# A change to a kernel

A Trainium2 kernel in raw Bass. Each change is traced through the code before it is run; then its result is given, and at the end why.

## The inputs

The reference program's inputs, by name, type and shape:

~~~text
x: float32 [32, 64, 256]
ctx_2048: float32 [32, 64, 256]
g_xattn: float32 [1]
g_ffn: float32 [1]
L0_xattn_gamma: float32 []
L0_ffn_router_weight: float32 [16, 256]
L0_ffn_router_bias: float32 [16]
L0_ffn_gate_up_proj: float32 [16, 256, 512]
L0_ffn_gate_up_proj_bias: float32 [16, 512]
L0_ffn_down_proj: float32 [16, 256, 256]
L0_ffn_down_proj_bias: float32 [16, 256]
~~~

## The kernel

This version passes the check below. Parts that the changes do not touch are left out, as marked.

~~~python
from contextlib import ExitStack
import concourse.bass as bass
from concourse import mybir
F32 = mybir.dt.float32
BF16 = mybir.dt.bfloat16
U32 = mybir.dt.uint32
I32 = mybir.dt.int32
ALU = mybir.AluOpType
ACT = mybir.ActivationFunctionType
AX = mybir.AxisListType
IndexOnAxis = bass.IndirectOffsetOnAxis
P = 128
EPS = 1e-5
ALPHA = 1.702
LIMIT = 7.0
HEADS = 8
TOPK = 4
MROW = 96
MB_PARTS = 3
def flamingo_gated_kernel(nc, x, ctx_in, g_xattn, g_ffn, gamma, router_w, router_b,
                          gate_up, gate_up_b, down, down_b, out):
    NB, CH, L = x.shape
    DH = CH // HEADS
    E, H, F2 = gate_up.shape
    D = F2 // 2
    TOK = NB * CH
    NT = TOK // P
    PAIRS = 2 * HEADS
    HC = H // P
    SCALE = float(DH) ** -0.5
    NPROD = 6
    STK = NPROD * DH
    REGION = P + TOK
    ROWS = E * REGION + P
    YSLOTS = 12
    PW = H + E
    MT = TOK * TOPK // P + E
    MWORDS = MT // 4 + 1
    SKIP = 2 * TOK * TOPK
    assert (P, L, MT % 4) == (2 * CH, H, 0)
    x_rows = x.rearrange("b c l -> (b c) l")
    ctx_rows = ctx_in.rearrange("b c l -> (b c) l")
    out_rows = out.rearrange("b c l -> (b c) l")
    stacks = nc.dram_tensor("stacks", [NT, 2 * NPROD, P, L], BF16, kind="Internal").ap()
    att_raw = nc.dram_tensor("att_raw", [NB * 2, P, L], F32, kind="Internal").ap()
    rden_dram = nc.dram_tensor("rden_dram", [NB * HEADS, L], F32, kind="Internal").ap()
    xd = nc.dram_tensor("xd", [ROWS, PW], F32, kind="Internal").ap()
    yd = nc.dram_tensor("yd", [TOPK * TOK, H], F32, kind="Internal").ap()
    with ExitStack() as stack:
        def sb(name, shape, dt):
            return stack.enter_context(nc.sbuf_tensor(name, shape, dt))
        def sem(name):
            return stack.enter_context(nc.semaphore(name))
        bank = [stack.enter_context(nc.psum_tensor(f"bank{i}", [P, 512], F32)) for i in range(8)]
        S1, ST = bank[0:2], bank[2:4]
        PV, MVB, HB, RB = bank[4:8]
        GU, XTB, ATB, YB = bank[0:2], bank[2], bank[3], bank[4:6]
        wgu = sb("wgu", [P, E, HC, F2], F32)
        wdn = sb("wdn", [P, E, HC, H], F32)
        xs = sb("xs", [P, NT, L], F32)
# ... lines 61 to 63 left out
        stk = area[:, 4096:12288].bitcast(BF16).rearrange("p (s two j l) -> p s two j l", s=4, two=2, j=HEADS)
# ... lines 65 to 68 left out
        vt = work[:, 4096:5120].rearrange("p (s c j v) -> p s c j v", s=2, c=2, j=PAIRS)
# ... lines 70 to 105 left out
        zpay = sb("zpay", [P, PW], F32)
        wr = sb("wr", [P, HC, E], F32)
# ... lines 108 to 118 left out
        seen = sb("seen", [P, 2, E], BF16)
# ... lines 120 to 123 left out
        gates = sb("gates", [P, 3], F32)
        minus_half = sb("minus_half", [P, 1], F32)
        ident = sb("ident", [P, P], F32)
        identb = sb("identb", [P, P], BF16)
        before = sb("before", [P, P], BF16)
        ones = sb("ones", [P, P], BF16)
        iota_i = work[:, 0:3 * TOPK * E].bitcast(I32).rearrange("p (n k e) -> p n k e", n=3, k=TOPK)
        iota_f = sb("iota_f", [P, 3, TOPK, E], F32)
        e_iota, k_base, e_region = iota_f[:, 0], iota_f[:, 1], iota_f[:, 2, 0]
        tok_i = sb("tok_i", [P, NT], I32)
        tok_f = sb("tok_f", [P, NT], F32)
# ... lines 135 to 137 left out
        cnt, tiles_of, ends, begins, base, started, done, held = (sb(n, [P, E], F32) for n in
            ("cnt", "tiles_of", "ends", "begins", "base", "started", "done", "held"))
# ... lines 140 to 145 left out
        tab_word = sb("tab_word", [1, MWORDS], I32)
        idxc = sb("idxc", [P, 4], U32)
        names = """passed x_in small_in w_in bias_in consts gates_ready wr_T wr_ready
            stats1 var1 var2 rstd1 q_ready k1_ready q1_ready kr_ready rem_ready k2_ready q2_ready split_ready stats1_link
            scores scores_T max_ready exp_ready pv_ready mpart_ready mpart_link m_T m_T_copied
            v_T v_T_copied o_copied rden_ready x1_ready x1_link stats2 stats2_link rstd2 h_ready h_T
            h_T_copied logits route_link route1 ranks route2 scattered counts table_link tile_rows_ready tile_rows_T table_ready stacks_set zpay_set late_link late_consts
            x_T x_T_copied gu_ready act_T act_T_copied y_ready y_copied biased gate_ready sig_ready act_link
            act_ready dest_ready wts_link wts_ready exp_w fin_ready rd_out zero_in x_in_late setup_link sum_link pow_link""".split()
        S = {n: sem(n) for n in names}
        parts_out = [sem(f"parts_out{i}") for i in range(2)]
        stk_in = [sem(f"stk_in{i}") for i in range(4)]
        mrow_in = [sem(f"mrow_in{i}") for i in range(4)]
        cs_in = [sem(f"cs_in{i}") for i in range(2)]
        cv_in = [sem(f"cv_in{i}") for i in range(2)]
# ... lines 161 to 165 left out
        y_out = [sem(f"y_out{i}") for i in range(4)]
        yk_in = [sem(f"yk_in{i}") for i in range(YSLOTS)]
        fin_out = sem("fin_out")
        class Step:
            def __init__(self, half, odd):
                self.half, self.odd, self.loop = half, odd, not isinstance(half, int)
            def on(self, lag):
                return self.loop or 0 <= 2 * self.half + self.odd - lag < NT
            def tile(self, lag):
                a, odd = divmod(self.odd - lag, 2)
                return 2 * self.half + 2 * a + odd, self.half + a, odd
            def least(self, v, small):
                return self.loop or v >= small
        LAST = NT + 5
        def steps(eng, body):
            for t in range(-2, 6):
                body(Step(t // 2, t % 2))
            with eng.Fori(3, 7) as half:
                body(Step(half, 0))
                body(Step(half, 1))
            for t in range(14, LAST):
                body(Step(t // 2, t % 2))
        def wait(eng, step, s, v):
            if step.least(v, 1):
                eng.wait_ge(s, v)
        def settle(eng):
            eng.sem_inc(S["passed"], 1)
        def chain(eng, s, per, u):
            count = [0]
            def link(ins):
                count[0] += 1
                assert count[0] <= per
                ins.then_inc(s, 1)
                eng.wait_ge(s, u * per + count[0])
            return link
        def chunk_loop(eng, body):
            for i in range(-1, 4):
                body(i // 4, i % 4)
            with eng.Fori(1, MT // 4 - 1) as quarter:
                for r in range(4):
                    body(quarter, r)
            for i in range(MT - 4, MT + 2):
                body(i // 4, i % 4)
        def etile(quarter, r, lag):
            a, slot = divmod(r - lag, 4)
            i = 4 * quarter + 4 * a + slot
            return i, quarter + a, slot, (not isinstance(i, int)) or 0 <= i < MT
        def tile_rows(rows, u):
            return rows[bass.ds(P * u, P)].rearrange("(a d) l -> d a l", d=DH)
        def experts_of(eng, quarter):
            held_word = eng.value_load(tab_word[0:1, bass.ds(quarter, 1)], min_val=0, max_val=2 ** 24 - 1)
            return lambda k: (held_word >> (4 * (k + 2))) & (E - 1)
        block = stack.enter_context(nc.Block())
        @block.sync
        def _(sp):
            for t in range(2):
                sp.dma_start(xs[:, t], tile_rows(x_rows, t)).then_inc(S["x_in"], 16)
            sp.dma_start(cs[:, 0], tile_rows(ctx_rows, 0)).then_inc(cs_in[0], 16)
            sp.dma_start(gates[:, 0:1], g_xattn.rearrange("(a b) -> a b", a=1).to_broadcast([P, 1])).then_inc(S["small_in"], 16)
            sp.dma_start(gates[:, 1:2], g_ffn.rearrange("(a b) -> a b", a=1).to_broadcast([P, 1])).then_inc(S["small_in"], 16)
            sp.dma_start(gates[:, 2:3], gamma.to_broadcast([P, 1])).then_inc(S["small_in"], 16)
            sp.dma_start(br[:], router_b.rearrange("(a e) -> a e", a=1).to_broadcast([P, E])).then_inc(S["small_in"], 16)
            sp.dma_start(wr_nat[:], router_w).then_inc(S["small_in"], 16)
            def stack_read(s, u, uh, r, b):
                sp.wait_ge(parts_out[r], 48 * (uh + 1))
                settle(sp)
                wait(sp, s, S["scores_T"], PAIRS * (u - 2) + HEADS * (b + 1))
                settle(sp)
                src = stacks[bass.ds(u, 1)].rearrange("o (two i) (d a) l -> (o i d) two a l", two=2, a=PAIRS)
                slot = 2 * r + b
                sp.dma_start(stk[0:STK, slot], src[:, :, HEADS * b:HEADS * (b + 1)]).then_inc(stk_in[slot], 16)
            def bias_load(to, rows, four):
                some = slice(4 * four, 4 * four + 4)
                sp.dma_start(to[:, some], rows[some].unsqueeze(0).to_broadcast([P, 4, rows.shape[1]])).then_inc(S["bias_in"], 16)
            def slot_bias(slot):
                sp.wait_ge(S["scores_T"], HEADS * (2 * NT - 3 + slot))
                bias_load(bias_gu, gate_up_b, slot)
            def body(s):
                t = None if s.loop else 2 * s.half + s.odd
                if s.on(3):
                    u, uh, r = s.tile(3)
                    sp.wait_ge(S["rden_ready"], u + 1)
                    settle(sp)
                    to = rden_dram[bass.ds(16 * u, 16)].rearrange("a (s i) -> (a s) i", s=8)
                    sp.dma_start(to, rden[:, r]).then_inc(S["rd_out"], 16)
                if s.on(0):
                    stack_read(s, *s.tile(0), 1)
                if s.on(-2) and (s.loop or t > -2):
                    u, uh, r = s.tile(-2)
                    wait(sp, s, S["rem_ready"], u - 1)
                    settle(sp)
                    sp.dma_start(cs[:, r], tile_rows(ctx_rows, u)).then_inc(cs_in[r], 16)
                if t == NT:
                    slot_bias(1)
                if s.on(-1):
                    u, uh, r = s.tile(-1)
# ... lines 262 to 272 left out
                if s.on(3):
                    u, uh, r = s.tile(3)
                    sp.wait_ge(S["rd_out"], 16 * (u + 1))
                    settle(sp)
                    wait(sp, s, S["x1_ready"], u)
# ... lines 278 to 280 left out
                if s.on(2):
                    u, uh, r = s.tile(2)
# ... lines 283 to 285 left out
                    wait(sp, s, S["rden_ready"], u - 1)
                    settle(sp)
                    sp.dma_start(den[:, r], src[DH].rearrange("a (s i) -> a s i", s=8)).then_inc(nat_in[r], 16)
                    wait(sp, s, S["x1_ready"], u - 1)
                    settle(sp)
                    sp.dma_start(nat[:, r], src[0:DH]).then_inc(nat_in[r], 16)
                if s.on(-1):
                    if t == -1:
                        sp.wait_ge(S["stacks_set"], 2)
                    stack_read(s, *s.tile(-1), 0)
                if t == NT:
                    bias_load(bias_dn, down_b, 0)
                if t == NT + 1:
                    slot_bias(3)
                if s.on(0):
                    expert = s.tile(0)[0]
                    if s.on(0) and (s.loop or expert > 0):
                        sp.wait_ge(S["m_T_copied"], 2 * expert + 1)
                        settle(sp)
                    sp.dma_start(wgu[:, expert], gate_up[expert].rearrange("(c p) f -> p c f", p=P)).then_inc(S["w_in"], 16)
                if s.on(0):
                    sp.dma_start(wdn[:, expert], down[expert].rearrange("(c p) f -> p c f", p=P)).then_inc(S["w_in"], 16)
                if t in range(4):
                    sp.wait_ge(S["zpay_set"], 1)
                    to = xd[4 * t * REGION:4 * (t + 1) * REGION].rearrange("(e r) f -> r e f", e=4)
                    sp.dma_start(to[0:P], zpay[:].unsqueeze(1).to_broadcast([P, 4, PW])).then_inc(S["zero_in"], 16)
                if t == 4:
                    sp.dma_start(xd[E * REGION:ROWS], zpay[:]).then_inc(S["zero_in"], 16)
                if t == NT - 2:
                    bias_load(bias_dn, down_b, 1)
                if t == NT - 1:
                    bias_load(bias_dn, down_b, 3)
                    slot_bias(0)
                if t == NT:
                    slot_bias(2)
            for t in range(2, NT):
                sp.dma_start(xs[:, t], tile_rows(x_rows, t)).then_inc(S["x_in_late"], 16)
            steps(sp, body)
            sp.wait_ge(S["tile_rows_ready"], 1)
            sp.wait_ge(S["zero_in"], 16 * (E // 4 + 1))
            for r in range(2):
                sp.wait_ge(sc_out[r], 16 * TOPK * NT // 2)
            def expert_loads(quarter, r):
                i, iq, slot, on = etile(quarter, r, -1)
                if on:
                    if not isinstance(iq, int) or iq >= 1:
                        sp.wait_ge(S["x_T"], i - 3)
                        sp.wait_ge(S["dest_ready"], i - 3)
                    row = sp.value_load(tab_row[0:1, bass.ds(i, 1)], min_val=0, max_val=ROWS - P)
                    sp.dma_start(xt[:, slot], xd[bass.ds(row, P)]).then_inc(xt_in[slot], 16)
            chunk_loop(sp, expert_loads)
            for r in range(4):
                sp.wait_ge(y_out[r], 16 * (MT // 4))
            yv = yd.rearrange("(k t p) f -> t p k f", k=TOPK, p=P)
            for u in range(YSLOTS):
                sp.dma_start(yk[:, u], yv[u]).then_inc(yk_in[u], 16)
            for u in range(NT):
                sp.wait_ge(S["fin_ready"], u + 1)
                if u + YSLOTS < NT:
                    sp.dma_start(yk[:, u], yv[u + YSLOTS]).then_inc(yk_in[u], 16)
                sp.dma_start(tile_rows(out_rows, u), xs[:, u]).then_inc(fin_out, 16)
            sp.wait_ge(fin_out, 16 * NT)
        @block.gpsimd
        def _(pool):
            link = chain(pool, S["setup_link"], 12, 0)
            link(nc.gpsimd.memset(zpay[:, 0:H], 0.0))
            nc.gpsimd.memset(zpay[:, H:PW].bitcast(U32), SKIP).then_inc(S["zpay_set"], 1)
            link(nc.gpsimd.memset(ident[:], 0.0))
            link(nc.gpsimd.affine_select(out=ident[:], in_=ident[:], compare_op=ALU.not_equal, fill=1.0, base=0,
                                         pattern=[[-1, P]], channel_multiplier=1))
            link(nc.gpsimd.tensor_copy(identb[:], ident[:]))
            link(nc.gpsimd.memset(ones[:], 1.0))
            link(nc.gpsimd.affine_select(out=before[:], in_=ones[:], compare_op=ALU.is_gt, fill=0.0, base=0,
                                         pattern=[[1, P]], channel_multiplier=-1))
            nc.gpsimd.memset(minus_half[:], -0.5)
            nc.gpsimd.memset(vt[:, :, :, :, DH:2 * DH], 1.0)
            nc.gpsimd.memset(seen[:], 0.0)
            nc.gpsimd.iota(iota_i[:, 0], pattern=[[0, TOPK], [1, E]], base=0, channel_multiplier=0)
            nc.gpsimd.iota(iota_i[:, 1], pattern=[[TOK, TOPK], [0, E]], base=0, channel_multiplier=0)
            nc.gpsimd.iota(iota_i[:, 2], pattern=[[0, TOPK], [REGION, E]], base=P, channel_multiplier=0)
            link(nc.gpsimd.iota(tok_i[:], pattern=[[P, NT]], base=0, channel_multiplier=1))
            nc.gpsimd.tensor_copy(iota_f[:], iota_i[:])
            link(nc.gpsimd.tensor_copy(tok_f[:], tok_i[:]))
            nc.gpsimd.tensor_copy(tok_f[:], tok_f[:]).then_inc(S["consts"], 1)
            def late_consts():
                nc.gpsimd.memset(stk[:, :, 0].bitcast(F32), 0.0).then_inc(S["stacks_set"], 1)
                nc.gpsimd.memset(etab[:], 0.0)
                nc.gpsimd.memset(upto[:], 1.0)
                nc.gpsimd.tensor_scalar(minus_row[:], tok_f[:, 0:1], float(-P), float(-P), ALU.mult, ALU.add)
                nc.gpsimd.tensor_copy(tile_no[:], tok_f[:, 0:1]).then_inc(S["late_link"], 1)
                pool.wait_ge(S["late_link"], 1)
                nc.gpsimd.affine_select(out=upto[:], in_=upto[:], compare_op=ALU.is_ge, fill=0.0, base=0,
                                        pattern=[[1, E], [-1, E]], channel_multiplier=0).then_inc(S["late_consts"], 1)
            def rstd(rs, u, r, got, done):
                pool.wait_ge(got, u + 1)
                settle(pool)
                nc.gpsimd.tensor_tensor(rs[:, r, 1:2], rs[:, r, 0:1], minus_half[:], ALU.pow).then_inc(done, 1)
            def max_parts(s, b):
                n = 2 * s.tile(0)[0] + b
                b = b % 2
                pool.wait_ge(S["max_ready"], HEADS * (n + 1))
                link = chain(pool, S["mpart_link"], 3, n)
                wait(pool, s, S["m_T"], n - 1)
                settle(pool)
                link(nc.gpsimd.tensor_copy(mpart[:, b, 0], mx[:, b]))
                link(nc.gpsimd.tensor_tensor(mrem[:, b], mx[:, b], mpart[:, b, 0], ALU.subtract))
                settle(pool)
                link(nc.gpsimd.tensor_copy(mpart[:, b, 1], mrem[:, b]))
                nc.gpsimd.tensor_tensor(mpart[:, b, 2], mrem[:, b], mpart[:, b, 1], ALU.subtract).then_inc(S["mpart_ready"], 1)
            def scatter_rows(s, choices):
                u, uh, r = s.tile(5)
                pool.wait_ge(S["route2"], u + 1)
                settle(pool)
                for k in choices:
                    nc.gpsimd.indirect_dma_start(out=xd, out_offset=IndexOnAxis(slots[:, r, k:k + 1], 0),
                                                 in_=pay[:, r], in_offset=None).then_inc(sc_out[r], 16)
            def body(s):
                if not s.loop and 2 * s.half + s.odd == -1:
                    late_consts()
                if s.on(1):
                    max_parts(s, -1)
                if s.on(4):
                    u, uh, r = s.tile(4)
                    rstd(rs2, u, r, S["var2"], S["rstd2"])
                if s.on(5):
                    scatter_rows(s, (0,))
                if s.on(-2):
                    u, uh, r = s.tile(-2)
                    pool.wait_ge(S["k1_ready"], u + 1)
                    nc.gpsimd.tensor_tensor(kr[:], cs[:, r], parts[:, r, K1], ALU.subtract).then_inc(S["kr_ready"], 1)
                    rstd(rs1, u, r, S["var1"], S["rstd1"])
                if s.on(0):
                    max_parts(s, 0)
                if s.on(3):
                    u, uh, r = s.tile(3)
                    pool.wait_ge(nat_in[r], 32 * (uh + 1))
                    pool.wait_ge(rdb_in, 16 * (u + 1))
                    link = chain(pool, S["x1_link"], 1, u)
                    link(nc.gpsimd.tensor_tensor(nat[:, r], nat[:, r], rdb[:], ALU.mult))
                    nc.gpsimd.tensor_tensor(xs[:, u], xs[:, u], nat[:, r], ALU.add).then_inc(S["x1_ready"], 1)
                if s.on(-2):
                    u, uh, r = s.tile(-2)
                    pool.wait_ge(S["q1_ready"], u + 1)
                    nc.gpsimd.tensor_tensor(qf[:], qf[:], parts[:, r, Q1], ALU.subtract).then_inc(S["rem_ready"], 1)
                if s.on(5):
                    scatter_rows(s, (1,))
                if s.on(-2):
                    u, uh, r = s.tile(-2)
                    pool.wait_ge(S["k2_ready"], u + 1)
                    nc.gpsimd.tensor_tensor(parts[:, r, K3], kr[:], parts[:, r, K2], ALU.subtract)
                    pool.wait_ge(S["q2_ready"], u + 1)
                    nc.gpsimd.tensor_tensor(parts[:, r, Q3], qf[:], parts[:, r, Q2], ALU.subtract).then_inc(S["split_ready"], 1)
                if s.on(5):
                    scatter_rows(s, (2, 3))
            steps(pool, body)
            def scatter(quarter, r):
                i, iq, slot, on = etile(quarter, r, 2)
                if on:
                    pool.wait_ge(S["y_copied"], i + 1)
                    settle(pool)
                    nc.gpsimd.indirect_dma_start(out=yd, out_offset=IndexOnAxis(idxc[:, slot:slot + 1], 0),
                                                 in_=ysb[:, slot], in_offset=None, bounds_check=TOPK * TOK - 1,
                                                 oob_is_err=False).then_inc(y_out[slot], 16)
            chunk_loop(pool, scatter)
        @block.scalar
        def _(act_e):
            act_e.wait_ge(S["small_in"], 80)
            nc.scalar.activation(gates[:, 0:2], gates[:, 0:2], ACT.Tanh).then_inc(S["gates_ready"], 1)
            act_e.wait_ge(S["wr_T"], 1)
            nc.scalar.copy(wr[:], HB[:, 0:HC * E].rearrange("p (c e) -> p c e", c=HC)).then_inc(S["wr_ready"], 1)
            def body(s):
                for b in range(2):
                    for j in range(HEADS):
                        if s.on(1):
                            u = s.tile(1)[0]
                            n = PAIRS * u + HEADS * b + j
                            act_e.wait_ge(S["scores_T"], n + 1)
                            wait(act_e, s, S["pv_ready"], 2 * (2 * u + b - 1) + j // 4 + 1)
                            nc.scalar.activation(prob[:, j], ST[j % 2][:], ACT.Exp, scale=SCALE).then_inc(S["exp_ready"], 1)
                        at = HEADS * b + j
                        if s.on(-2):
                            u, uh, r = s.tile(-2)
                            if at == 5:
                                act_e.wait_ge(cs_in[r], 16 * (uh + 1))
                                wait(act_e, s, parts_out[r], 48 * uh)
                                wait(act_e, s, S["split_ready"], u)
                                nc.scalar.copy(parts[:, r, K1], cs[:, r]).then_inc(S["k1_ready"], 1)
                            if at == 10:
                                act_e.wait_ge(S["q_ready"], u + 1)
                                nc.scalar.copy(parts[:, r, Q1], qf[:]).then_inc(S["q1_ready"], 1)
                            if at == 9:
                                act_e.wait_ge(S["kr_ready"], u + 1)
                                nc.scalar.copy(parts[:, r, K2], kr[:]).then_inc(S["k2_ready"], 1)
                            if at == 13:
                                act_e.wait_ge(S["rem_ready"], u + 1)
                                nc.scalar.copy(parts[:, r, Q2], qf[:]).then_inc(S["q2_ready"], 1)
                        if at == 8 and s.on(0):
                            t, th, r = s.tile(0)
                            act_e.wait_ge(S["v_T"], t + 1)
                            wait(act_e, s, S["pv_ready"], 4 * (t - 1))
                            nc.scalar.copy(vt[:, r, :, :, 0:DH],
                                           HB[:, 0:2 * P].rearrange("p (c j v) -> p c j v", c=2, j=PAIRS)).then_inc(S["v_T_copied"], 1)
                        if j == 3 and (s.on(0) if b else s.on(1)):
                            n = 2 * s.tile(0)[0] + b - 1
                            rm = (b - 1) % 2
                            slot = (2 * s.odd + b - 1) % 4
                            act_e.wait_ge(S["m_T"], n + 1)
                            wait(act_e, s, mrow_in[(slot - 2) % 4], 16 * ((s.half if 2 * s.odd + b - 1 >= 0 else s.half - 1) + (1 if slot >= 2 else 0)))
                            nc.scalar.copy(mT[:, rm], MVB[0:MB_PARTS * PAIRS, 0:P // 2].bitcast(BF16)).then_inc(S["m_T_copied"], 1)
                        if j == 3 and (s.on(1) if b else s.on(2)):
                            n = 2 * s.tile(0)[0] + b - 3
                            act_e.wait_ge(S["pv_ready"], 2 * (n + 1))
                            wait(act_e, s, o_out, 16 * n)
                            nc.scalar.copy(osb[:], PV[:]).then_inc(S["o_copied"], 1)
                        if j == 4:
                            if s.on(0) if b else s.on(1):
                                n = 2 * s.tile(0)[0] + b - 1
                                slot = (2 * s.odd + b - 1) % 4
                                act_e.wait_ge(S["m_T_copied"], n + 1)
                                act_e.dma_start(stk[MROW:MROW + MB_PARTS, slot, 0], mT[:, (b - 1) % 2]).then_inc(mrow_in[slot], 16)
                            if s.on(1) if b else s.on(2):
                                n = 2 * s.tile(0)[0] + b - 3
                                act_e.wait_ge(S["o_copied"], n + 1)
                                act_e.dma_start(att_raw[bass.ds(2 * n, 2)].rearrange("a p l -> p a l"),
                                                osb[:].rearrange("p (a l) -> p a l", a=2)).then_inc(o_out, 16)
                        if at == 7 and s.on(4):
                            u = s.tile(4)[0]
                            act_e.wait_ge(S["h_T"], u + 1)
                            wait(act_e, s, S["logits"], u)
                            nc.scalar.copy(hT[:], HB[:, 2 * P:4 * P].rearrange("p (c q) -> p c q", c=HC)).then_inc(S["h_T_copied"], 1)
            steps(act_e, body)
            act_e.wait_ge(S["wts_link"], 1)
            nc.scalar.activation(wts[:], wts[:], ACT.Exp).then_inc(S["exp_w"], 1)
            def expert_act(quarter, r):
                i, iq, slot, on = etile(quarter, r, -1)
                if on:
                    act_e.wait_ge(S["x_T"], i + 1)
                    if not isinstance(i, int) or i >= 2:
                        act_e.wait_ge(S["gu_ready"], i - 1)
                    nc.scalar.copy(xT[:, slot % 2], XTB[:, 0:H]).then_inc(S["x_T_copied"], 1)
                i, iq, slot, on = etile(quarter, r, 0)
                if on:
                    act_e.wait_ge(S["gate_ready"], i + 1)
                    if not isinstance(i, int) or i >= 2:
                        act_e.wait_ge(S["act_ready"], i - 1)
                    nc.scalar.activation(glu[:, slot % 2], gub[:, slot % 2, :, 0], ACT.Sigmoid, scale=ALPHA).then_inc(S["sig_ready"], 1)
                i, iq, slot, on = etile(quarter, r, 1)
                if on:
                    act_e.wait_ge(S["act_T"], i + 1)
                    if not isinstance(i, int) or i >= 2:
                        act_e.wait_ge(S["y_ready"], i - 1)
                    nc.scalar.copy(actT[:, slot % 2], ATB[:, 0:D]).then_inc(S["act_T_copied"], 1)
            chunk_loop(act_e, expert_act)
        @block.vector
        def _(dve):
            nc.vector.memset(PV[:], 0.0)
            nc.vector.memset(stk[:, :, 1].bitcast(U32), 0xBF80BF80).then_inc(S["stacks_set"], 1)
            dve.wait_ge(S["consts"], 1)
            dve.wait_ge(S["gates_ready"], 1)
            nc.vector.tensor_tensor(gates[:, 2:3], gates[:, 0:1], gates[:, 2:3], ALU.mult).then_inc(S["gates_ready"], 1)
            dve.wait_ge(S["gates_ready"], 2)
            def route(s, at):
                u, uh, r = s.tile(4)
                if s.on(4):
                    done = 10 * u
                    if at == 10:
                        dve.wait_ge(S["logits"], u + 1)
                        nc.vector.tensor_tensor(lg[:], RB[:, 0:E], br[:], ALU.add).then_inc(S["route_link"], 1)
                    if at == 11:
                        dve.wait_ge(S["route_link"], done + 1)
                        settle(dve)
                        nc.vector.max(best[:], lg[:]).then_inc(S["route_link"], 1)
                    if at == 12:
                        dve.wait_ge(S["route_link"], done + 2)
                        nc.vector.tensor_copy(top[:, bass.ds(u, 1)], best[:].unsqueeze(1))
                        nc.vector.max_index(tidx[:], best[:], lg[:]).then_inc(S["route_link"], 1)
                        dve.wait_ge(S["route_link"], done + 3)
                        nc.vector.tensor_copy(tidf[:], tidx[:, 0:TOPK]).then_inc(S["route_link"], 1)
                    if at == 13:
                        dve.wait_ge(S["route_link"], done + 4)
                        nc.vector.tensor_tensor(hot[:], e_iota, tidf[:].unsqueeze(2).to_broadcast([P, TOPK, E]),
                                                ALU.is_equal).then_inc(S["route_link"], 1)
                    if at == 14:
                        dve.wait_ge(S["route_link"], done + 5)
                        with nc.allow_low_precision("counts up to 16"):
                            nc.vector.tensor_reduce(pick[:, r], hot[:].rearrange("p k e -> p e k"), AX.X, ALU.add).then_inc(S["route_link"], 1)
                        nc.vector.tensor_tensor(tmp[:], hot[:], k_base, ALU.mult).then_inc(S["route_link"], 1)
                    if at == 15:
                        dve.wait_ge(S["route_link"], done + 7)
                        nc.vector.tensor_tensor(seen[:, 1 - r], seen[:, r], pick[:, r], ALU.add).then_inc(S["route1"], 1)
                        nc.vector.tensor_reduce(dst[:], tmp[:].rearrange("p k e -> p e k"), AX.X, ALU.add).then_inc(S["route_link"], 1)
                u, uh, r = s.tile(5)
                if s.on(5):
                    done = 10 * u + 8
                    if at == 0:
                        dve.wait_ge(S["route_link"], done)
                        settle(dve)
                        nc.vector.tensor_scalar(pay[:, r, H:PW].bitcast(U32), dst[:], tok_f[:, bass.ds(u, 1)], None, ALU.add)
                    if at == 2:
                        dve.wait_ge(S["ranks"], u + 1)
                        nc.vector.tensor_tensor(slot_base[:], RB[:, E:2 * E], e_region, ALU.add).then_inc(S["route_link"], 1)
                    if at == 3:
                        dve.wait_ge(S["route_link"], done + 1)
                        nc.vector.tensor_tensor(tmp[:], hot[:], slot_base[:].unsqueeze(1).to_broadcast([P, TOPK, E]),
                                                ALU.mult).then_inc(S["route_link"], 1)
                    if at == 4:
                        dve.wait_ge(S["route_link"], done + 2)
                        with nc.allow_low_precision("whole numbers under 2 ** 24"):
                            nc.vector.tensor_reduce(slots[:, r], tmp[:], AX.X, ALU.add).then_inc(S["route2"], 1)
            def body(s):
                for at in range(PAIRS):
                    b, j = divmod(at, HEADS)
                    if s.on(0):
                        t = s.tile(0)[0]
                        dve.wait_ge(S["scores"], PAIRS * t + at + 1)
                        if j == 0:
                            wait(dve, s, S["mpart_ready"], 2 * t + b - 1)
                        nc.vector.tensor_reduce(mx[:, b, 2 * j:2 * j + 2], S1[j % 2][:].rearrange("p (c l) -> p c l", c=2),
                                                AX.X, ALU.max).then_inc(S["max_ready"], 1)
                    if s.on(4) and at == 0:
                        u, uh, r = s.tile(4)
                        dve.wait_ge(S["x1_ready"], u + 1)
                        nc.vector.bn_stats(st2[:], xs[:, u]).then_inc(S["stats2_link"], 1)
                    if s.on(4) and at == 1:
                        u, uh, r = s.tile(4)
                        dve.wait_ge(S["stats2_link"], u + 1)
                        settle(dve)
                        nc.vector.bn_aggr(mv2[:, r], st2[:]).then_inc(S["stats2"], 1)
                    if s.on(-2) and at == 5:
                        u, uh, r = s.tile(-2)
                        dve.wait_ge(S["x_in"], 32)
                        if s.loop or u >= 2:
                            dve.wait_ge(S["x_in_late"], 16 * (NT - 2))
                        nc.vector.bn_stats(st1[:], xs[:, u]).then_inc(S["stats1_link"], 1)
                    if s.on(-2) and at == 6:
                        u, uh, r = s.tile(-2)
                        dve.wait_ge(S["stats1_link"], u + 1)
                        settle(dve)
                        nc.vector.bn_aggr(mv1[:, r], st1[:]).then_inc(S["stats1"], 1)
                    if s.on(4) and at == 2:
                        u, uh, r = s.tile(4)
                        dve.wait_ge(S["stats2"], u + 1)
                        nc.vector.tensor_scalar(rs2[:, r, 0:1], mv2[:, r, 1:2], EPS, None, ALU.add).then_inc(S["var2"], 1)
                    if s.on(-2) and at == 7:
                        u, uh, r = s.tile(-2)
                        dve.wait_ge(S["stats1"], u + 1)
                        nc.vector.tensor_scalar(rs1[:, r, 0:1], mv1[:, r, 1:2], EPS, None, ALU.add).then_inc(S["var1"], 1)
                    if s.on(4) and at == 4:
                        u, uh, r = s.tile(4)
                        dve.wait_ge(S["rstd2"], u + 1)
                        wait(dve, s, sc_out[r], 16 * TOPK * uh)
                        nc.vector.tensor_scalar(pay[:, r, 0:H], xs[:, u], mv2[:, r, 0:1], rs2[:, r, 1:2],
                                                ALU.subtract, ALU.mult).then_inc(S["h_ready"], 1)
                    if s.on(-2) and at == 9:
                        u, uh, r = s.tile(-2)
                        dve.wait_ge(S["rstd1"], u + 1)
                        wait(dve, s, S["split_ready"], u)
                        nc.vector.tensor_scalar(qf[:], xs[:, u], mv1[:, r, 0:1], rs1[:, r, 1:2],
                                                ALU.subtract, ALU.mult).then_inc(S["q_ready"], 1)
                    if s.on(2) and at == 13:
                        u, uh, r = s.tile(2)
                        dve.wait_ge(nat_in[r], 32 * (uh + 1))
                        wait(dve, s, S["rd_out"], 16 * (u - 1))
                        nc.vector.reciprocal(rden[:, r], den[:, r]).then_inc(S["pow_link"], 1)
                    if s.on(2) and at == 14:
                        u, uh, r = s.tile(2)
                        dve.wait_ge(S["pow_link"], u + 1)
                        nc.vector.tensor_scalar(rden[:, r], rden[:, r], gates[:, 2:3], None, ALU.mult).then_inc(S["rden_ready"], 1)
                    route(s, at)
# ... lines 655 to 675 left out
            nc.vector.tensor_scalar(ntab[:, 3:4], ntab[:, 0:1], float(E - 1), None, ALU.min).then_inc(S["tile_rows_T"], 1)
            dve.wait_ge(S["tile_rows_T"], 2)
            nc.vector.tensor_copy(tab_row[:], MVB[0:1, 0:MT]).then_inc(S["tile_rows_ready"], 1)
            link(nc.vector.tensor_copy(etab[:, 2:MT + 2], MVB[0:1, P:P + MT]))
            def tile_of_word(k):
                return etab[:, k:k + 4 * (MWORDS - 1) + 1:4]
# ... lines 682 to 684 left out
            nc.vector.scalar_tensor_tensor(tab_word[:], word[:], 16.0, tile_of_word(0), ALU.mult, ALU.add).then_inc(S["table_ready"], 1)
# ... lines 686 to 691 left out
            nc.vector.tensor_tensor(wts[:], wts[:], wsum[:].unsqueeze(2).to_broadcast([P, NT, TOPK]), ALU.mult).then_inc(S["wts_ready"], 1)
# ... lines 693 to 705 left out
                    nc.vector.tensor_copy(idxc[:, slot:slot + 1], xt[:, slot, bass.ds(e + H, 1)].bitcast(U32)).then_inc(S["dest_ready"], 1)
# ... lines 707 to 724 left out
                    nc.vector.scalar_tensor_tensor(act[:, slot % 2], up, 1.0, glu[:, slot % 2], ALU.add, ALU.mult).then_inc(S["act_ready"], 1)
# ... lines 726 to 737 left out
        def _(pe):
# ... lines 739 to 744 left out
            def value_product(s, n, lag, b, quad, c):
                u, uh, r = s.tile(lag)
# ... lines 747 to 758 left out
            def body(s):
                t = s.tile(0)[0]
                for at in range(PAIRS):
                    b, j = divmod(at, HEADS)
                    if s.on(1):
                        u, uh, r = s.tile(1)
# ... lines 765 to 774 left out
                    if s.on(0):
                        t, th, r = s.tile(0)
# ... lines 777 to 785 left out
                    if at == 0 and s.on(5):
                        u, uh, r = s.tile(5)
                        pe.wait_ge(S["route1"], u + 1)
                        nc.tensor.matmul(RB[:, E:2 * E], before[:], pick[:, r], start=True, stop=False)
                        nc.tensor.matmul(RB[:, E:2 * E], ones[:], seen[:, r], start=False, stop=True).then_inc(S["ranks"], 1)
                    if at == 4 and s.on(0):
                        t, th, r = s.tile(0)
# ... lines 793 to 805 left out
                    if at == 6 and s.on(4):
                        u, uh, r = s.tile(4)
# ... lines 808 to 812 left out
                    if at == 9 and s.on(4):
                        u = s.tile(4)[0]
# ... lines 815 to 827 left out
            nc.tensor.matmul(RB[:, 0:E], ones[:], seen[:, NT % 2], start=True, stop=True).then_inc(S["counts"], 1)
            pe.wait_ge(S["tile_rows_T"], 1)
            nc.tensor.transpose(MVB[0:1, 0:MT], ntab[0:MT, 2:3], ident[0:MT, 0:MT])
            nc.tensor.transpose(MVB[0:1, P:P + MT], ntab[0:MT, 3:4], ident[0:MT, 0:MT]).then_inc(S["tile_rows_T"], 1)
# ... lines 832 to 874 left out
_INS = ["x", "ctx_2048", "g_xattn", "g_ffn", "L0_xattn_gamma", "L0_ffn_router_weight", "L0_ffn_router_bias",
        "L0_ffn_gate_up_proj", "L0_ffn_gate_up_proj_bias", "L0_ffn_down_proj", "L0_ffn_down_proj_bias"]
def kernel(**inputs):
# ... lines 878 to 882 left out
    for name in _INS:
# ... lines 884 to 887 left out
        args.append(nc.dram_tensor(f"in_{name}", a.shape, mybir.dt.from_np(a.dtype), kind="ExternalInput").ap())
    out = nc.dram_tensor("out_x", inputs["x"].shape, F32, kind="ExternalOutput").ap()
# ... lines 890 to 893 left out
~~~

## The check

Each version is built for the chip and then run in the instruction-level simulator with its race detector on. The run must end, and the outputs must be finite and agree with the reference within bounds. A version can fail by a data race, a semaphore race, a deadlock, NaN or inf, wrong values, a read of memory that it has not written, or a refusal by the build. The simulator fills memory that was never written with NaN and refuses most reads of bytes that still belong to an earlier tile.

## Change 1, to the kernel above

~~~diff
--- before.py
+++ after.py
@@ -34,10 +34,10 @@
     ROWS = E * REGION + P
     YSLOTS = 12
     PW = H + E
-    MT = TOK * TOPK // P + E
-    MWORDS = MT // 4 + 1
+    MT = (TOK * TOPK - E) // P + E
+    MWORDS = (MT + 5) // 4
     SKIP = 2 * TOK * TOPK
-    assert (P, L, MT % 4) == (2 * CH, H, 0)
+    assert (P, L) == (2 * CH, H)
     x_rows = x.rearrange("b c l -> (b c) l")
     ctx_rows = ctx_in.rearrange("b c l -> (b c) l")
     out_rows = out.rearrange("b c l -> (b c) l")
@@ -149,9 +149,9 @@
             stats1 var1 var2 rstd1 q_ready k1_ready q1_ready kr_ready rem_ready k2_ready q2_ready split_ready stats1_link
             scores scores_T max_ready exp_ready pv_ready mpart_ready mpart_link m_T m_T_copied
             v_T v_T_copied o_copied rden_ready x1_ready x1_link stats2 stats2_link rstd2 h_ready h_T
-            h_T_copied logits route_link route1 ranks route2 scattered counts table_link tile_rows_ready tile_rows_T table_ready stacks_set zpay_set late_link late_consts
+            h_T_copied logits route_link route1 ranks route2 scattered counts table_link tile_rows_ready tile_rows_T table_ready stacks_set half_set zpay_set late_link late_consts
             x_T x_T_copied gu_ready act_T act_T_copied y_ready y_copied biased gate_ready sig_ready act_link
-            act_ready dest_ready wts_link wts_ready exp_w fin_ready rd_out zero_in x_in_late setup_link sum_link pow_link""".split()
+            act_ready dest_ready wts_link wts_ready exp_w fin_ready rd_out zero_in x_in_next x_in_late setup_link sum_link pow_link""".split()
         S = {n: sem(n) for n in names}
         parts_out = [sem(f"parts_out{i}") for i in range(2)]
         stk_in = [sem(f"stk_in{i}") for i in range(4)]
@@ -201,10 +201,11 @@
         def chunk_loop(eng, body):
             for i in range(-1, 4):
                 body(i // 4, i % 4)
-            with eng.Fori(1, MT // 4 - 1) as quarter:
+            last = (MT - 1) // 4
+            with eng.Fori(1, last) as quarter:
                 for r in range(4):
                     body(quarter, r)
-            for i in range(MT - 4, MT + 2):
+            for i in range(4 * last, MT + 2):
                 body(i // 4, i % 4)
         def etile(quarter, r, lag):
             a, slot = divmod(r - lag, 4)
@@ -218,9 +219,11 @@
         block = stack.enter_context(nc.Block())
         @block.sync
         def _(sp):
-            for t in range(2):
-                sp.dma_start(xs[:, t], tile_rows(x_rows, t)).then_inc(S["x_in"], 16)
+            sp.dma_start(xs[:, 0], tile_rows(x_rows, 0)).then_inc(S["x_in"], 16)
             sp.dma_start(cs[:, 0], tile_rows(ctx_rows, 0)).then_inc(cs_in[0], 16)
+            sp.dma_start(xs[:, 1], tile_rows(x_rows, 1)).then_inc(S["x_in"], 16)
+            for t in (2, 3):
+                sp.dma_start(xs[:, t], tile_rows(x_rows, t)).then_inc(S["x_in_next"], 16)
             sp.dma_start(gates[:, 0:1], g_xattn.rearrange("(a b) -> a b", a=1).to_broadcast([P, 1])).then_inc(S["small_in"], 16)
             sp.dma_start(gates[:, 1:2], g_ffn.rearrange("(a b) -> a b", a=1).to_broadcast([P, 1])).then_inc(S["small_in"], 16)
             sp.dma_start(gates[:, 2:3], gamma.to_broadcast([P, 1])).then_inc(S["small_in"], 16)
@@ -250,6 +253,9 @@
                     sp.dma_start(to, rden[:, r]).then_inc(S["rd_out"], 16)
                 if s.on(0):
                     stack_read(s, *s.tile(0), 1)
+                if t == 0:
+                    for v in range(4, NT):
+                        sp.dma_start(xs[:, v], tile_rows(x_rows, v)).then_inc(S["x_in_late"], 16)
                 if s.on(-2) and (s.loop or t > -2):
                     u, uh, r = s.tile(-2)
                     wait(sp, s, S["rem_ready"], u - 1)
@@ -289,14 +295,14 @@
                     wait(sp, s, S["x1_ready"], u - 1)
                     settle(sp)
                     sp.dma_start(nat[:, r], src[0:DH]).then_inc(nat_in[r], 16)
+                if t == NT + 2:
+                    slot_bias(3)
                 if s.on(-1):
                     if t == -1:
                         sp.wait_ge(S["stacks_set"], 2)
                     stack_read(s, *s.tile(-1), 0)
                 if t == NT:
                     bias_load(bias_dn, down_b, 0)
-                if t == NT + 1:
-                    slot_bias(3)
                 if s.on(0):
                     expert = s.tile(0)[0]
                     if s.on(0) and (s.loop or expert > 0):
@@ -318,8 +324,6 @@
                     slot_bias(0)
                 if t == NT:
                     slot_bias(2)
-            for t in range(2, NT):
-                sp.dma_start(xs[:, t], tile_rows(x_rows, t)).then_inc(S["x_in_late"], 16)
             steps(sp, body)
             sp.wait_ge(S["tile_rows_ready"], 1)
             sp.wait_ge(S["zero_in"], 16 * (E // 4 + 1))
@@ -335,7 +339,7 @@
                     sp.dma_start(xt[:, slot], xd[bass.ds(row, P)]).then_inc(xt_in[slot], 16)
             chunk_loop(sp, expert_loads)
             for r in range(4):
-                sp.wait_ge(y_out[r], 16 * (MT // 4))
+                sp.wait_ge(y_out[r], 16 * ((MT + 3 - r) // 4))
             yv = yd.rearrange("(k t p) f -> t p k f", k=TOPK, p=P)
             for u in range(YSLOTS):
                 sp.dma_start(yk[:, u], yv[u]).then_inc(yk_in[u], 16)
@@ -347,28 +351,30 @@
             sp.wait_ge(fin_out, 16 * NT)
         @block.gpsimd
         def _(pool):
-            link = chain(pool, S["setup_link"], 12, 0)
-            link(nc.gpsimd.memset(zpay[:, 0:H], 0.0))
+            nc.gpsimd.memset(minus_half[:], -0.5).then_inc(S["half_set"], 1)
+            pool.wait_ge(S["half_set"], 1)
+            nc.gpsimd.memset(stk[:, :, 0].bitcast(F32), 0.0).then_inc(S["stacks_set"], 1)
+            nc.gpsimd.memset(zpay[:, 0:H], 0.0)
             nc.gpsimd.memset(zpay[:, H:PW].bitcast(U32), SKIP).then_inc(S["zpay_set"], 1)
-            link(nc.gpsimd.memset(ident[:], 0.0))
-            link(nc.gpsimd.affine_select(out=ident[:], in_=ident[:], compare_op=ALU.not_equal, fill=1.0, base=0,
-                                         pattern=[[-1, P]], channel_multiplier=1))
-            link(nc.gpsimd.tensor_copy(identb[:], ident[:]))
-            link(nc.gpsimd.memset(ones[:], 1.0))
-            link(nc.gpsimd.affine_select(out=before[:], in_=ones[:], compare_op=ALU.is_gt, fill=0.0, base=0,
-                                         pattern=[[1, P]], channel_multiplier=-1))
-            nc.gpsimd.memset(minus_half[:], -0.5)
-            nc.gpsimd.memset(vt[:, :, :, :, DH:2 * DH], 1.0)
-            nc.gpsimd.memset(seen[:], 0.0)
-            nc.gpsimd.iota(iota_i[:, 0], pattern=[[0, TOPK], [1, E]], base=0, channel_multiplier=0)
-            nc.gpsimd.iota(iota_i[:, 1], pattern=[[TOK, TOPK], [0, E]], base=0, channel_multiplier=0)
-            nc.gpsimd.iota(iota_i[:, 2], pattern=[[0, TOPK], [REGION, E]], base=P, channel_multiplier=0)
-            link(nc.gpsimd.iota(tok_i[:], pattern=[[P, NT]], base=0, channel_multiplier=1))
-            nc.gpsimd.tensor_copy(iota_f[:], iota_i[:])
-            link(nc.gpsimd.tensor_copy(tok_f[:], tok_i[:]))
-            nc.gpsimd.tensor_copy(tok_f[:], tok_f[:]).then_inc(S["consts"], 1)
-            def late_consts():
-                nc.gpsimd.memset(stk[:, :, 0].bitcast(F32), 0.0).then_inc(S["stacks_set"], 1)
+            def constants():
+                link = chain(pool, S["setup_link"], 12, 0)
+                link(nc.gpsimd.memset(ident[:], 0.0))
+                link(nc.gpsimd.affine_select(out=ident[:], in_=ident[:], compare_op=ALU.not_equal, fill=1.0, base=0,
+                                             pattern=[[-1, P]], channel_multiplier=1))
+                link(nc.gpsimd.tensor_copy(identb[:], ident[:]))
+                link(nc.gpsimd.memset(ones[:], 1.0))
+                link(nc.gpsimd.affine_select(out=before[:], in_=ones[:], compare_op=ALU.is_gt, fill=0.0, base=0,
+                                             pattern=[[1, P]], channel_multiplier=-1))
+                nc.gpsimd.memset(vt[:, :, :, :, DH:2 * DH], 1.0)
+                nc.gpsimd.memset(seen[:], 0.0)
+                nc.gpsimd.iota(iota_i[:, 0], pattern=[[0, TOPK], [1, E]], base=0, channel_multiplier=0)
+                nc.gpsimd.iota(iota_i[:, 1], pattern=[[TOK, TOPK], [0, E]], base=0, channel_multiplier=0)
+                nc.gpsimd.iota(iota_i[:, 2], pattern=[[0, TOPK], [REGION, E]], base=P, channel_multiplier=0)
+                link(nc.gpsimd.iota(tok_i[:], pattern=[[P, NT]], base=0, channel_multiplier=1))
+                nc.gpsimd.tensor_copy(iota_f[:], iota_i[:])
+                link(nc.gpsimd.tensor_copy(tok_f[:], tok_i[:]))
+                nc.gpsimd.tensor_copy(tok_f[:], tok_f[:]).then_inc(S["consts"], 1)
+                pool.wait_ge(S["consts"], 1)
                 nc.gpsimd.memset(etab[:], 0.0)
                 nc.gpsimd.memset(upto[:], 1.0)
                 nc.gpsimd.tensor_scalar(minus_row[:], tok_f[:, 0:1], float(-P), float(-P), ALU.mult, ALU.add)
@@ -400,15 +406,17 @@
                     nc.gpsimd.indirect_dma_start(out=xd, out_offset=IndexOnAxis(slots[:, r, k:k + 1], 0),
                                                  in_=pay[:, r], in_offset=None).then_inc(sc_out[r], 16)
             def body(s):
-                if not s.loop and 2 * s.half + s.odd == -1:
-                    late_consts()
+                t = None if s.loop else 2 * s.half + s.odd
+                tail = not s.loop and t > NT
+                if t == -1:
+                    constants()
                 if s.on(1):
                     max_parts(s, -1)
                 if s.on(4):
                     u, uh, r = s.tile(4)
                     rstd(rs2, u, r, S["var2"], S["rstd2"])
                 if s.on(5):
-                    scatter_rows(s, (0,))
+                    scatter_rows(s, range(TOPK) if tail else (0,))
                 if s.on(-2):
                     u, uh, r = s.tile(-2)
                     pool.wait_ge(S["k1_ready"], u + 1)
@@ -427,7 +435,7 @@
                     u, uh, r = s.tile(-2)
                     pool.wait_ge(S["q1_ready"], u + 1)
                     nc.gpsimd.tensor_tensor(qf[:], qf[:], parts[:, r, Q1], ALU.subtract).then_inc(S["rem_ready"], 1)
-                if s.on(5):
+                if s.on(5) and not tail:
                     scatter_rows(s, (1,))
                 if s.on(-2):
                     u, uh, r = s.tile(-2)
@@ -435,7 +443,7 @@
                     nc.gpsimd.tensor_tensor(parts[:, r, K3], kr[:], parts[:, r, K2], ALU.subtract)
                     pool.wait_ge(S["q2_ready"], u + 1)
                     nc.gpsimd.tensor_tensor(parts[:, r, Q3], qf[:], parts[:, r, Q2], ALU.subtract).then_inc(S["split_ready"], 1)
-                if s.on(5):
+                if s.on(5) and not tail:
                     scatter_rows(s, (2, 3))
             steps(pool, body)
             def scatter(quarter, r):
@@ -449,11 +457,13 @@
             chunk_loop(pool, scatter)
         @block.scalar
         def _(act_e):
-            act_e.wait_ge(S["small_in"], 80)
-            nc.scalar.activation(gates[:, 0:2], gates[:, 0:2], ACT.Tanh).then_inc(S["gates_ready"], 1)
-            act_e.wait_ge(S["wr_T"], 1)
-            nc.scalar.copy(wr[:], HB[:, 0:HC * E].rearrange("p (c e) -> p c e", c=HC)).then_inc(S["wr_ready"], 1)
             def body(s):
+                if not s.loop and 2 * s.half + s.odd == -1:
+                    act_e.wait_ge(S["small_in"], 80)
+                    nc.scalar.activation(gates[:, 0:2], gates[:, 0:2], ACT.Tanh).then_inc(S["gates_ready"], 1)
+                if not s.loop and 2 * s.half + s.odd == 0:
+                    act_e.wait_ge(S["wr_T"], 1)
+                    nc.scalar.copy(wr[:], HB[:, 0:HC * E].rearrange("p (c e) -> p c e", c=HC)).then_inc(S["wr_ready"], 1)
                 for b in range(2):
                     for j in range(HEADS):
                         if s.on(1):
@@ -539,11 +549,6 @@
         @block.vector
         def _(dve):
             nc.vector.memset(PV[:], 0.0)
-            nc.vector.memset(stk[:, :, 1].bitcast(U32), 0xBF80BF80).then_inc(S["stacks_set"], 1)
-            dve.wait_ge(S["consts"], 1)
-            dve.wait_ge(S["gates_ready"], 1)
-            nc.vector.tensor_tensor(gates[:, 2:3], gates[:, 0:1], gates[:, 2:3], ALU.mult).then_inc(S["gates_ready"], 1)
-            dve.wait_ge(S["gates_ready"], 2)
             def route(s, at):
                 u, uh, r = s.tile(4)
                 if s.on(4):
@@ -593,6 +598,13 @@
                         with nc.allow_low_precision("whole numbers under 2 ** 24"):
                             nc.vector.tensor_reduce(slots[:, r], tmp[:], AX.X, ALU.add).then_inc(S["route2"], 1)
             def body(s):
+                if not s.loop and 2 * s.half + s.odd == -1:
+                    nc.vector.memset(stk[:, :, 1].bitcast(U32), 0xBF80BF80).then_inc(S["stacks_set"], 1)
+                if not s.loop and 2 * s.half + s.odd == 1:
+                    dve.wait_ge(S["consts"], 1)
+                    dve.wait_ge(S["gates_ready"], 1)
+                    nc.vector.tensor_tensor(gates[:, 2:3], gates[:, 0:1], gates[:, 2:3], ALU.mult).then_inc(S["gates_ready"], 1)
+                    dve.wait_ge(S["gates_ready"], 2)
                 for at in range(PAIRS):
                     b, j = divmod(at, HEADS)
                     if s.on(0):
@@ -613,9 +625,12 @@
                         nc.vector.bn_aggr(mv2[:, r], st2[:]).then_inc(S["stats2"], 1)
                     if s.on(-2) and at == 5:
                         u, uh, r = s.tile(-2)
-                        dve.wait_ge(S["x_in"], 32)
-                        if s.loop or u >= 2:
-                            dve.wait_ge(S["x_in_late"], 16 * (NT - 2))
+                        if s.loop or u >= 4:
+                            dve.wait_ge(S["x_in_late"], 16 * (NT - 4))
+                        elif u >= 2:
+                            dve.wait_ge(S["x_in_next"], 32)
+                        else:
+                            dve.wait_ge(S["x_in"], 32)
                         nc.vector.bn_stats(st1[:], xs[:, u]).then_inc(S["stats1_link"], 1)
                     if s.on(-2) and at == 6:
                         u, uh, r = s.tile(-2)
~~~

### Trace

**Step 1. Hunks in order.**
1. `MT`, `MWORDS`, and the `MT % 4` assert.
2. New semaphores `half_set`, `x_in_next`.
3. `chunk_loop` bounds.
4. SP start: `xs[:,0]`, `cs[:,0]`, `xs[:,1]`, then `xs` 2 and 3 on `x_in_next`.
5. SP body t == 0: `xs` 4..15 on `x_in_late`.
6. `slot_bias(3)` from t = NT+1 to t = NT+2; the old late load loop goes.
7. `y_out` final waits.
8. Pool start: `minus_half`, stk and zpay memsets first; `constants()` at t = -1.
9. Pool tail: four scatters together for t > NT.
10. ACT: Tanh to t = -1, `wr` copy from HB to t = 0.
11. DVE: stk memset to t = -1; consts and gates work to t = 1; new x waits.

**Step 2. Sizes.** P = 2·CH gives CH = 64 and DH = 8. S1 splits 512 columns by c = 2, so L = H = 256. E = 16 from the four groups of four experts, and expert index = tile index gives NT = 16 and TOK = 2048. Old MT = 64+16 = 80. New MT = 8176//128+16 = 79. The sum of ceil(c/128) over 16 experts is at most floor((8192+16·127)/128) = 79, so no real tile is lost. MWORDS = 84//4 = 21, as before, so the `tile_of_word` slices have the same length. The declaration of `etab` is not printed; if its width follows MT, the last slice is undetermined, and no printed line shows a fault.

**Step 3. chunk_loop.** last = 78//4 = 19. The trips are i = -1..3, then 4..75, then 76..80. Lag -1 at quarter 18, r 3 gives tile 76; at i = 77 it gives tile 78, and i = 78 gives 79, which is off. Lag 2 at i = 80: quarter 20, r 0, divmod(-2,4) = (-1,2), tile 78, the last. A middle trip, quarter 10, r 1, lag 2, gives slot 3, tile 39. Word index 20 is the highest, inside 21 words.

**Step 4. y_out.** Slots 0, 1, 2 hold 20 tiles and slot 3 holds 19. (82, 81, 80, 79)//4 = 20, 20, 20, 19. All four targets can be reached and cover every scatter.

**Step 5. Table transposes.** `ntab[0:MT, 2:3]` now has 79 partitions, and the output has 79 fp32 columns. The Trainium skill's PSUM page confines the paired-slot trouble to 1- and 2-byte transposes; these are fp32. `etab[:, 2:MT+2]` leaves column 81 on as the Pool memset's zero.

**Step 6. x loads.** u 0, 1 wait `x_in` 32 from two DMAs; u 2, 3 wait `x_in_next` 32 from two; u ≥ 4 waits 16·12 = 192 from v = 4..15. Each target is the full total of its semaphore, so no partial engine completions can satisfy it. The loop's first u is 8, inside the late case. Could the DVE at t = 2 wait for loads SP never issues? SP issues them at t = 0 after `stack_read`, whose scores_T targets are below 1 there, and whose parts_out depends on tile 0 splitting only. The cycle does not exist.

**Step 7. Pool start.** `rstd` at t = -2 reads `minus_half`, ordered by the wait on `half_set` 1. The first zpay memset has lost its link; `zpay_set` rides on the second. Each Q7 is strict FIFO and an instruction completes only when all eight cores have drained, so the second's completion implies the first's. The chain counts 7 links of 12. `constants()` waits consts 1 before reading `tok_f` for `minus_row`.

**Step 8. iota_i in work[:,0:192].** It is now written at t = -1, with tile 0 live. What shares those bytes? The view lines are left out. `cs` cannot: its load had no wait against the old iota either. `vt` is 4096:5120. Eight `prob` rows of 512 fp32 would fill exactly 0:4096, an inference; `prob` is first written at t = 1 after `scores_T`. PE's setup makes `wr_T` from wr_nat, presumably using `ident` and thus waiting on consts; with that order the iota reads are finished. No printed line places qf, kr or parts there.

**Step 9. stacks_set.** Pool increments early; DVE increments at the start of its t = -1. SP waits 2 before the first `stack_read`. DVE leaves t = -2 once `rstd1` arrives, which needs Pool t = -2, which needs `k1_ready` from ACT. ACT t = -2 now needs nothing from PE. All proceed. The two memsets touch different halves of `two`, and mrow DMAs come after `m_T`.

**Step 10. Start-up deadlock?** Pool reaches `constants()` after t = -2; its k2 and q2 waits are met by ACT at = 9 and 13, with DVE q_ready at at = 9. Then consts frees PE, `wr_T` frees ACT at t = 0, and wr_ready follows. ACT t = -1 has Tanh, needing small_in 80, which SP issues at its start. DVE t = 1 waits gates_ready 1, already given. Nothing circles.

**Step 11. Waits that moved on DVE.** consts and gates_ready formerly came first. Readers of `e_iota`, `tok_f`, `seen`, `br` on DVE start at t = 4, and `gates[:,2:3]` is read at t = 2, at = 14. The t = 1 block precedes them, and the self-wait on 2 orders the product. The PV memset remains first and precedes every DVE increment that PE's later value products inherit.

**Step 12. HB.** ACT reads `HB[:, 0:HC*E]` at t = 0, and PE writes v_T in HB columns 0:256 at at = 4 of t = 0. Formerly the copy preceded ACT's parts copies, so split_ready, parts_out and stk_in also ordered it. That indirect order is gone. Only a PE wait on `wr_ready` before v_T remains to order them. `wr_ready` exists and ACT increments it; its wait is in left-out PE lines. If it stood only before the logits, this would be a race. The printed lines do not establish that. A wait placed in PE setup is fed by ACT t = 0 without a cycle.

**Step 13. SP bias and Pool tail.** `slot_bias(3)` waits 8·32 = 256 = 16·16, reached at PE t = 16; SP passes t = 18 once. For t = 17..20, u = 12..15, Pool needs route2, produced on DVE at at = 4 after `rstd2`, which Pool issues before the scatters. The first scatter had this same wait at this place. sc_out still gains 64 per tile, and the x1 add follows without being needed for that route2.

**Step 14. Weighing.** No printed line fails. The riskiest new access is ACT's late read of HB against v_T, closed only if the unseen PE wait on `wr_ready` comes before v_T; next is the iota scratch in work. The MT arithmetic is tight but exact. The forecast is a pass, with a data race as the chief alternative.

Verdict before the run: it passes the check (chance of passing: 77 in 100).

### Result

The version passed the check.

## Why change 1 passed

A near version failed with a data race:

~~~text
RaceCondition: Single-core race (core 0)
READ(tok_f) without proper synchronization with prior op WRITE(tok_f) which is Pool instruction #28, but this READ is only synchronized with Pool instructions through #27.
Prior Instruction I-968 :  PL TensorCopy wait:S[setup_link]>=7 out=[dt.float32@tok_f_set:[[16, 128], [1, 16]]] in=[dt.float32@tok_f_set:[[16, 128], [1, 16]]]  update:S[consts]++1
[cut]
~~~

From that version to this one:

~~~diff
--- before.py
+++ after.py
@@ -375,4 +375,5 @@
                 link(nc.gpsimd.tensor_copy(tok_f[:], tok_i[:]))
                 nc.gpsimd.tensor_copy(tok_f[:], tok_f[:]).then_inc(S["consts"], 1)
+                pool.wait_ge(S["consts"], 1)
                 nc.gpsimd.memset(etab[:], 0.0)
                 nc.gpsimd.memset(upto[:], 1.0)
~~~

`constants()` issues the last write of `tok_f`, the self-copy that increments `consts`, and shortly after it reads `tok_f[:, 0:1]` for `minus_row` and `tile_no` on the same engine. `pool.wait_ge(S["consts"], 1)` stands between them.

The near version lacks only that line. Its message names a read of `tok_f` that is synchronized only through Pool #27, while the write is Pool #28, the TensorCopy with `wait:S[setup_link]>=7` and `update:S[consts]++1`. The reader is not printed; likely it is the `minus_row` `tensor_scalar`, the first later read.

In the earlier kernel, Pool also did not wait on `consts` itself. DVE did, before its loop. `late_consts()` ran at t = -1, after Pool had waited for `var1` at t = -2, which DVE increments only after that wait. This change moves DVE's wait to t = 1 and joins the two blocks, so the indirect order is gone.

The deciding rule comes from the message: a Pool read needs a wait or an explicit drain that covers the earlier Pool write. The Trainium skill's GPSIMD page is narrower: it requires a wait when a different core wrote the partitions. Both operands here start at partition 0 and span 128, so each core reads its own partitions. Harm on a chip from the missing line is doubtful and was not run.

The trace in hindsight. The forecast was right. Step 7 decided it: it counts 7 links and states that `constants()` waits for `consts` at 1 before `tok_f` is read for `minus_row`, the very pair the near run concerns. It does not say that the earlier kernel relied on DVE's wait through `var1`. Steps 8, 10 and 12 rested partly on left-out lines: the layout of `work`, PE's wait on `consts`, and PE's wait on `wr_ready` before `v_T`. Step 13's time for `scores_T` reaching 256 also depends on them. The pass settles, for the checker, the doubts about the `HB` read and the iota scratch, and shows that the `MT` of 79 ran with no fault; it settles nothing about the chip.

To carry over. When a setup block on one engine is moved or merged and another engine's early wait is postponed, check each later same-engine read of the setup's last result for a wait of its own, since the old order may have run through the other engine.
